# A change to a kernel

A Trainium2 kernel in Tile for eight cores. Each change is traced through the code before it is run; then its result is given, and at the end why.

## The inputs

From the reference program:

~~~python
kernel_name = 'mk_flamingo_gated_d1_seqx_r2_763abb'
~~~

The reference program's inputs, by name, type and shape, before any split over the cores:

~~~text
x: bfloat16 [16, 256, 2048]
ctx_1024: bfloat16 [16, 256, 512]
g_xattn: bfloat16 [1]
g_ffn: bfloat16 [1]
L0_xattn_Wq: bfloat16 [256, 256]
L0_xattn_Wk: bfloat16 [256, 256]
L0_xattn_Wv: bfloat16 [256, 256]
L0_xattn_Wskip: bfloat16 [256, 256]
L0_ffn_lora_A: bfloat16 [8, 16, 2048]
L0_ffn_lora_B: bfloat16 [8, 2048, 16]
L0_ffn_W: bfloat16 [2048, 2048]
L0_ffn_bias: bfloat16 [2048]
L0_ffn_lora_weights: bfloat16 [8]
~~~

## The kernel

This version passes the check below.

~~~python
import concourse.bass as bass
import concourse.tile as tile
from concourse import mybir
from concourse.libnrt import PhysicalAddress, get_dma_mask_from_physical, logical_to_physical_core_id
ALL = ("core_a", "core_b", "hbm")
BF = mybir.dt.bfloat16
F32 = mybir.dt.float32
ACT = mybir.ActivationFunctionType
ALU = mybir.AluOpType
AX = mybir.AxisListType
def input_shard_spec():
    return {
        "x": (ALL, None, None),
        "ctx_1024": (ALL, None, None),
        "L0_ffn_W": (ALL, None),
        "L0_ffn_lora_B": (None, ALL, None),
    }
def _phys(logical, node):
    return logical_to_physical_core_id(logical, node & 1, trn_type="TRN2")
def kernel(tc, ins, outs):
    nc = tc.nc
    out = outs[0]
    x, ctx = ins["x"], ins["ctx_1024"]
    P, N, M, C = 128, 2048, 512, 256
    NT, NCH = N // P, 4
    GROUPS = [list(range(8))]
    LO, HI = 2.0 ** -100, 2.0 ** 100
    QUARTERS = tuple((512 * k, 512) for k in range(4))
    PIECES = {(0, 0): QUARTERS, (0, 1): QUARTERS, (1, 0): QUARTERS,
              (1, 1): QUARTERS[:1] + tuple((256 * k, 256) for k in range(2, 8))}
    OWN = {k: {1: ((0, 1024),), 3: ((1024, 1024),)} for k in ((0, 0), (0, 1), (1, 0))}
    OWN[1, 1] = {2: ((0, 1024),), 5: ((1024, 768),), 6: ((1024 + 768, 256),)}
    from contextlib import ExitStack
    with ExitStack() as st:
        cst = st.enter_context(tc.sbuf_pool(name="cst", bufs=1))
        wrk = st.enter_context(tc.sbuf_pool(name="wrk", bufs=2))
        ps = st.enter_context(tc.psum_pool(name="ps", bufs=2))
        early = tc.sbuf_pool(name="early", bufs=1)
        ear = early.__enter__()
        xs = [[cst.tile([P, N], BF, name=f"xs{b}{t}") for t in range(2)] for b in range(2)]
        cx = [cst.tile([P, 2, M], BF, name=f"cx{b}") for b in range(2)]
        wq = ear.tile([P, 4, 2, C], BF, name="wq")
        small = cst.tile([P, 2], BF, name="small")
        Wsh = ear.tile([P, 2, N], BF, name="Wsh")
        la = ear.tile([P, N], BF, name="la")
        lb = ear.tile([P, 2, 8, 16], BF, name="lb")
        lw = ear.tile([8, 1], BF, name="lw")
        bb = cst.tile([P, N], BF, name="bb")
        def wload(eng, i, k):
            eng.dma_start(out=wq[:, i], in_=ins["L0_xattn_" + k][:, :].rearrange("(t p) c -> p t c", p=P))
        nc.gpsimd.dma_start(out=small[:, 0:1], in_=ins["g_xattn"][:].partition_broadcast(P))
        nc.gpsimd.dma_start(out=small[:, 1:2], in_=ins["g_ffn"][:].partition_broadcast(P))
        nc.gpsimd.dma_start(out=lw[:], in_=ins["L0_ffn_lora_weights"][:].rearrange("(n a) -> n a", a=1))
        for k in range(2):
            sl = slice(k * 1024, (k + 1) * 1024)
            nc.sync.dma_start(out=xs[0][0][:, sl], in_=x[0, 0:P, sl])
            nc.scalar.dma_start(out=xs[0][1][:, sl], in_=x[0, P:2 * P, sl])
        wload(nc.sync, 0, "Wq")
        wload(nc.scalar, 1, "Wk")
        nc.scalar.dma_start(out=cx[0][:], in_=ctx[0, :, :].rearrange("(t p) m -> p t m", p=P))
        wload(nc.sync, 2, "Wv")
        wload(nc.sync, 3, "Wskip")
        nc.sync.dma_start(out=Wsh[:], in_=ins["L0_ffn_W"][:, :].rearrange("(t p) n -> p t n", p=P))
        nc.sync.dma_start(out=la[:], in_=ins["L0_ffn_lora_A"][:, :, :].rearrange("n r d -> (n r) d"))
        for t in range(2):
            nc.sync.dma_start(out=lb[:, t], in_=ins["L0_ffn_lora_B"][:, t * P:(t + 1) * P, :].rearrange("n p r -> p n r"))
        nc.sync.dma_start(out=xs[1][0][:], in_=x[1, 0:P, :])
        nc.sync.dma_start(out=cx[1][:], in_=ctx[1, :, :].rearrange("(t p) m -> p t m", p=P))
        nc.sync.dma_start(out=xs[1][1][:], in_=x[1, P:2 * P, :])
        nc.sync.dma_start(out=bb[:], in_=ins["L0_ffn_bias"][:].partition_broadcast(P))
        identf = cst.tile([P, P], F32, name="identf")
        nc.gpsimd.memset(identf[:], 1.0)
        nc.gpsimd.affine_select(out=identf[:], in_=identf[:], compare_op=ALU.is_equal, fill=0.0, base=0,
                                pattern=[[-1, P]], channel_multiplier=1)
        ident = cst.tile([P, P], BF, name="ident")
        nc.gpsimd.tensor_copy(ident[:], identf[:])
        eye2 = cst.tile([P, 2, C], BF, name="eye2")
        nc.gpsimd.memset(eye2[:], 0.0)
        for t in range(2):
            nc.gpsimd.tensor_copy(eye2[:, t, t * P:(t + 1) * P], identf[:])
        nhalf = cst.tile([P, 2], F32, name="nhalf")
        nc.gpsimd.memset(nhalf[:], -0.5)
        onesc = cst.tile([P, 1], BF, name="onesc")
        nc.gpsimd.memset(onesc[:], 1.0)
        VT = [cst.tile([P, 4, C + 2], BF, name=f"VT{b}") for b in range(2)]
        for b in range(2):
            nc.gpsimd.memset(VT[b][:, :, C:C + 2], 1.0)
        th = cst.tile([P, 2], F32, name="th")
        nc.scalar.activation(th[:], nhalf[:], ACT.Exp)
        nc.scalar.activation(th[:], small[:, 0:2], ACT.Tanh)
        tx, tf = th[:, 0:1], th[:, 1:2]
        sel = ear.tile([8, P], BF, name="sel")
        nc.gpsimd.memset(sel[:], 2.0)
        nc.gpsimd.affine_select(out=sel[:], in_=sel[:], compare_op=ALU.is_ge, fill=0.0, base=0,
                                pattern=[[1, P]], channel_multiplier=-16)
        nc.gpsimd.affine_select(out=sel[:], in_=sel[:], compare_op=ALU.is_ge, fill=0.0, base=15,
                                pattern=[[-1, P]], channel_multiplier=16)
        zeros = ear.tile([P, 512], BF, name="zeros")
        nc.vector.memset(zeros[:], 0.0)
        def warm_up():
            pz = ps.tile([P, 512], F32, name="pz", tag="sk")
            for _ in range(12):
                nc.tensor.matmul(pz[:], zeros[:, 0:P], zeros[:], start=True, stop=True)
        AT = cst.tile([P, 2, C], BF, name="AT")
        wvT = cst.tile([P, 2, C], BF, name="wvT")
        wsT = cst.tile([P, 2, C], F32, name="wsT")
        def prep_keys_weight():
            pa = ps.tile([P, 2, 512], F32, name="pa", tag="e")
            for h in range(2):
                for t in range(2):
                    nc.tensor.matmul(pa[:, h, 0:C], wq[:, 1, t, h * P:(h + 1) * P], wq[:, 0, t, :], start=(t == 0), stop=(t == 1))
            nc.scalar.activation(AT[:], pa[:, :, 0:C], ACT.Copy, scale=1.0 / 16.0)
        def prep_weight(i, dst):
            pv = ps.tile([P, 2, C], BF, name="pv", tag="sk")
            for h in range(2):
                for t in range(2):
                    nc.tensor.transpose(pv[:, h, t * P:(t + 1) * P], wq[:, i, t, h * P:(h + 1) * P], ident[:])
            nc.scalar.activation(dst[:], pv[:], ACT.Identity, scale=tx)
        st1 = cst.tile([P, 4, 4, 6], F32, name="st1")
        mv = cst.tile([P, 4, 2], F32, name="mv")
        rr = cst.tile([P, 4], F32, name="rr")
        S = [cst.tile([P, 2, C], BF, name=f"S{b}") for b in range(2)]
        Kr = [cst.tile([P, 2, M], BF, name=f"Kr{b}") for b in range(2)]
        def prep_values(b):
            pv = ps.tile([P, 4, C], F32, name="pvv", tag="e")
            for mt in range(4):
                for h in range(2):
                    nc.tensor.matmul(pv[:, mt, :], cx[b][:, h, mt * P:(mt + 1) * P], wvT[:, h, :], start=(h == 0), stop=(h == 1))
            nc.scalar.copy(VT[b][:, :, 0:C], pv[:])
        def bn(b, t, k):
            nc.vector.bn_stats(st1[:, b * 2 + t, k, :], xs[b][t][:, k * 512:(k + 1) * 512])
        def rstd(b, t):
            i = b * 2 + t
            nc.vector.bn_aggr(mv[:, i, :], st1[:, i, :, :].rearrange("p a b -> p (a b)"))
            nc.vector.tensor_scalar(rr[:, i:i + 1], mv[:, i, 1:2], 1e-5, None, ALU.add)
            nc.gpsimd.tensor_tensor(rr[:, i:i + 1], rr[:, i:i + 1], nhalf[:, 0:1], ALU.pow)
        def centre(b, t):
            i = b * 2 + t
            nc.vector.tensor_scalar(xs[b][t][:], xs[b][t][:], mv[:, i, 0:1], None, ALU.subtract)
        def stats(b, t):
            for k in range(4):
                bn(b, t, k)
            rstd(b, t)
            centre(b, t)
        def prep_keys(b, t):
            i = b * 2 + t
            pk = ps.tile([P, M], F32, name="pk", tag="acc")
            for h in range(2):
                nc.tensor.matmul(pk[:], AT[:, h, t * P:(t + 1) * P], cx[b][:, h, :], start=(h == 0), stop=(h == 1))
            nc.scalar.activation(Kr[b][:, t, :], pk[:], ACT.Identity, scale=rr[:, i:i + 1])
        def prep_skip(b, t):
            i = b * 2 + t
            nc.vector.scalar_tensor_tensor(S[b][:, t, :], wsT[:, t, :], rr[:, i:i + 1], eye2[:, t, :], ALU.mult, ALU.add)
        Wt = cst.tile([P, 8, NT * C], BF, name="Wt")
        Wl = ear.tile([P, NT, C], BF, name="Wl")
        bT = ear.tile([P, C], BF, name="bT")
        sums = ear.tile([P, 3], F32, name="sums")
        nmean = ear.tile([P, 3], F32, name="nmean")
        junk = ear.tile([P, N], BF, name="junk")
        def ffn_sums():
            for t in range(2):
                nc.vector.tensor_scalar(junk[:], Wsh[:, t, :], 1.0, 0.0, ALU.mult, ALU.add, accum_out=sums[:, t:t + 1])
            nc.vector.tensor_scalar(junk[:], la[:], 1.0, 0.0, ALU.mult, ALU.add, accum_out=sums[:, 2:3])
            nc.vector.tensor_scalar(nmean[:], sums[:], 1.0 / N, None, ALU.mult)
        def ffn_centre():
            for t in range(2):
                nc.vector.tensor_scalar(Wsh[:, t, :], Wsh[:, t, :], nmean[:, t:t + 1], None, ALU.subtract)
            return nc.vector.tensor_scalar(la[:], la[:], nmean[:, 2:3], None, ALU.subtract).ins
        def ffn_lora():
            pb = ps.tile([P, C], BF, name="pb", tag="acc")
            for t in range(2):
                nc.tensor.transpose(pb[:, t * P:(t + 1) * P], lb[:, t].rearrange("p n r -> p (n r)"), ident[:])
            pq = ps.tile([P, 1], F32, name="pq", tag="sk")
            nc.tensor.matmul(pq[:], sel[:], lw[:], start=True, stop=True)
            coef = ear.tile([P, 1], F32, name="coef")
            nc.vector.tensor_copy(coef[:], pq[:])
            nc.vector.tensor_scalar(bT[:], pb[:], coef[:], None, ALU.mult)
        def prep_ffn(k0, k1):
            for k in range(k0, k1, 4):
                pw = ps.tile([P, 4, C], F32, name="pw", tag="e")
                for j in range(4):
                    sl = slice((k + j) * P, (k + j + 1) * P)
                    nc.tensor.matmul(pw[:, j, :], la[:, sl], bT[:], start=True, stop=False)
                    for t in range(2):
                        nc.tensor.matmul(pw[:, j, t * P:(t + 1) * P], Wsh[:, t, sl], ident[:], start=False, stop=(t == 1))
                nc.scalar.copy(Wl[:, k:k + 2, :], pw[:, 0:2, :])
                nc.vector.tensor_copy(Wl[:, k + 2:k + 4, :], pw[:, 2:4, :])
        def bias_rows():
            nc.vector.tensor_scalar(bb[:], bb[:], tf, None, ALU.mult)
        x1T = [cst.tile([P, NT, C], BF, name=f"x1T{b}") for b in range(2)]
        cnt = cst.tile([P, 2], F32, name="cnt")
        cntb = cst.tile([P, 2], BF, name="cntb")
        tot = cst.tile([1, 1], F32, name="tot")
        good = cst.tile([1, 1], mybir.dt.int32, name="good")
        RI = [cst.tile([P, NT], F32, name=f"RI{b}") for b in range(2)]
        def scores(b, ch):
            PT = wrk.tile([P, 4, 512], BF, name="PT")
            for m2 in range(2):
                e = ps.tile([P, 2, 512], F32, name="e", tag="e")
                for j in range(2):
                    for h in range(2):
                        nc.tensor.matmul(e[:, j, :], Kr[b][:, h, (2 * m2 + j) * P:(2 * m2 + j + 1) * P],
                                         xs[b][h][:, ch * 512:(ch + 1) * 512], start=(h == 0), stop=(h == 1))
                nc.scalar.activation(PT[:, 2 * m2:2 * m2 + 2, :], e[:], ACT.Exp)
            return PT
        def values(b, ch, PT):
            for j0 in (0, 2):
                sk = ps.tile([P, 2, C], F32, name="sk", tag="sk")
                for j in range(2):
                    sl = slice((ch * 4 + j0 + j) * P, (ch * 4 + j0 + j + 1) * P)
                    for h in range(2):
                        nc.tensor.matmul(sk[:, j, :], xs[b][h][:, sl], S[b][:, h, :], start=(h == 0), stop=(h == 1))
                for j in range(2):
                    nt = ch * 4 + j0 + j
                    acc = ps.tile([P, C + 1], F32, name="acc", tag="acc")
                    for mt in range(4):
                        nc.tensor.matmul(acc[:], PT[:, mt, (j0 + j) * P:(j0 + j + 1) * P], VT[b][:, mt, 0:C + 1],
                                         start=(mt == 0), stop=(mt == 3))
                    nc.vector.reciprocal(RI[b][:, nt:nt + 1], acc[:, C:C + 1])
                    tmp = wrk.tile([P, C], F32, name="tmp")
                    nc.scalar.activation(tmp[:], acc[:, 0:C], ACT.Identity, scale=RI[b][:, nt:nt + 1])
                    nc.vector.tensor_tensor(x1T[b][:, nt, :], sk[:, j, :], tmp[:], ALU.add)
        def flag(b):
            a = wrk.tile([P, NT], F32, name="fa")
            nc.vector.tensor_scalar(a[:], RI[b][:], LO, None, ALU.is_ge)
            nc.vector.scalar_tensor_tensor(a[:], RI[b][:], HI, a[:], ALU.is_le, ALU.mult, accum_out=cnt[:, b:b + 1])
        def flags():
            pc = ps.tile([1, 2], F32, name="pc", tag="e")
            nc.tensor.matmul(pc[:], onesc[:], cntb[:], start=True, stop=True)
            two = wrk.tile([1, 2], F32, name="two")
            nc.vector.tensor_scalar(two[:], pc[:], 1.0, 0.0, ALU.mult, ALU.add, accum_out=tot[:])
            nc.vector.tensor_copy(good[:], tot[:])
        def exact_attention(b):
            for nt in range(NT):
                sl = slice(nt * P, (nt + 1) * P)
                pe = ps.tile([P, M], F32, name="pe", tag="e")
                for h in range(2):
                    nc.tensor.matmul(pe[:], xs[b][h][:, sl], Kr[b][:, h, :], start=(h == 0), stop=(h == 1))
                nm = wrk.tile([P, 1], F32, name="nm")
                nc.vector.tensor_reduce(nm[:], pe[:], op=ALU.max, axis=AX.X, negate=True)
                p = wrk.tile([P, M], BF, name="p")
                rs = wrk.tile([P, 1], F32, name="rs")
                nc.scalar.activation(p[:], pe[:], ACT.Exp, bias=nm[:], accum_out=rs[:])
                ri = wrk.tile([P, 1], F32, name="ri")
                nc.vector.reciprocal(ri[:], rs[:])
                nc.vector.tensor_scalar(p[:], p[:], ri[:], None, ALU.mult)
                pt = ps.tile([P, 4, P], BF, name="pt", tag="acc")
                for mt in range(4):
                    nc.tensor.transpose(pt[:, mt, :], p[:, mt * P:(mt + 1) * P], ident[:])
                pts = wrk.tile([P, 4, P], BF, name="pts")
                nc.vector.tensor_copy(pts[:], pt[:])
                ac = ps.tile([P, C], F32, name="ac", tag="sk")
                for h in range(2):
                    nc.tensor.matmul(ac[:], xs[b][h][:, sl], S[b][:, h, :], start=(h == 0), stop=False)
                for mt in range(4):
                    nc.tensor.matmul(ac[:], pts[:, mt, :], VT[b][:, mt, 0:C], start=False, stop=(mt == 3))
                nc.scalar.copy(x1T[b][:, nt, :], ac[:])
        st2 = cst.tile([P, 4, 4, 6], F32, name="st2")
        mv2 = cst.tile([P, 4, 2], F32, name="mv2")
        s2 = cst.tile([P, 4], F32, name="s2")
        def ln2(b, t):
            i = b * 2 + t
            for k in range(4):
                pr = ps.tile([P, 512], BF, name="pr", tag="acc")
                for j in range(4):
                    nc.tensor.transpose(pr[:, j * P:(j + 1) * P], x1T[b][:, k * 4 + j, t * P:(t + 1) * P], ident[:])
                nc.vector.bn_stats(st2[:, i, k, :], pr[:])
                nc.vector.scalar_tensor_tensor(xs[b][t][:, k * 512:(k + 1) * 512], pr[:], mv[:, i, 0:1],
                                               bb[:, k * 512:(k + 1) * 512], ALU.add, ALU.add)
            nc.vector.bn_aggr(mv2[:, i, :], st2[:, i, :, :].rearrange("p a b -> p (a b)"))
            nc.vector.tensor_scalar(s2[:, i:i + 1], mv2[:, i, 1:2], 1e-5, None, ALU.add)
            if b:
                nc.scalar.activation(s2[:, i:i + 1], s2[:, i:i + 1], ACT.Sqrt)
                nc.vector.reciprocal(s2[:, i:i + 1], s2[:, i:i + 1])
            else:
                nc.gpsimd.tensor_tensor(s2[:, i:i + 1], s2[:, i:i + 1], nhalf[:, 0:1], ALU.pow)
            nc.vector.tensor_tensor(s2[:, i:i + 1], s2[:, i:i + 1], tf, ALU.mult)
        obs = {}
        def ffn_mm(b, t, c0, n, pf=None):
            if pf is None:
                pf = ps.tile([P, n], F32, name="pf", tag="sk")
            oc = c0 // 512
            for kt in range(NT):
                rhs = (Wt[:, 2 * oc:2 * oc + 2, kt * C:(kt + 1) * C] if n == 512 else
                       Wt[:, c0 // C, kt * C + c0 % C:kt * C + c0 % C + n])
                nc.tensor.matmul(pf[:], x1T[b][:, kt, t * P:(t + 1) * P], rhs, start=(kt == 0), stop=(kt == NT - 1))
            return pf
        def ffn_out(b, t, c0, n, pf):
            i = b * 2 + t
            if (b, t, c0 // 1024) not in obs:
                obs[b, t, c0 // 1024] = cst.tile([P, 1024], BF, name=f"ob{t}{c0 // 1024}", tag=f"ob{t}{c0 // 1024}")
            nc.vector.scalar_tensor_tensor(obs[b, t, c0 // 1024][:, c0 % 1024:c0 % 1024 + n], pf[:], s2[:, i:i + 1],
                                           xs[b][t][:, c0:c0 + n], ALU.mult, ALU.add)
        def ffn(b, t, oc, parts=(512,)):
            c0 = oc * 512
            for n in parts:
                ffn_out(b, t, c0, n, ffn_mm(b, t, c0, n))
                c0 += n
        def gather(b, t, land):
            def piece(c0, n):
                return obs[b, t, c0 // 1024][:, c0 % 1024:c0 % 1024 + n]
            rows = out[:, :, :].rearrange("(q b) c n -> b c q n", b=2)[b, t * P:(t + 1) * P]
            pieces = PIECES[b, t]
            with tc.collective(replica_groups=GROUPS, shared_outs=[land[:]], sems=len(pieces), stream=f"g{b}{t}") as cc:
                for arm in tc.SwitchCoreId([mybir.EngineType.Pool, mybir.EngineType.SP], n=256):
                    r = arm.logical % 8
                    l0 = arm.logical - r
                    if r:
                        tgt = PhysicalAddress.from_phys(_phys(l0, arm.node_id_4))
                        mask = get_dma_mask_from_physical(arm.pa.phys, tgt.phys)
                        for i, (c0, n) in enumerate(pieces):
                            cc.remote_dma(land[:, r - 1, c0:c0 + n], piece(c0, n), remote_sem=cc.sems[i],
                                          pid=tgt.pnc, routing_id=tgt.rid, dma_engine_mask=mask)
                    else:
                        cc.wait_entry_barrier(synchronizes=[land[:]])
                        inc = sum(bin(get_dma_mask_from_physical(_phys(l0 + q, arm.node_id_4), arm.pa.phys)).count("1")
                                  for q in range(1, 8))
                        for i, (c0, n) in enumerate(pieces):
                            for c1, m in OWN[b, t].get(i, ()):
                                nc.sync.dma_start(out=rows[:, 0, c1:c1 + m], in_=piece(c1, m))
                            cc.wait_inc(cc.sems[i], inc, acquire=[land[:, :, c0:c0 + n]])
                            nc.sync.dma_start(out=rows[:, 1:8, c0:c0 + n], in_=land[:, :, c0:c0 + n])
        PT = [[None] * NCH for _ in range(2)]
        ET = mybir.EngineType
        with tc.manual_schedule(engines={ET.PE, ET.Activation, ET.DVE}):
            warm_up()
            prep_keys_weight()
            prep_weight(2, wvT)
            for k in (0, 1):
                for t in range(2):
                    bn(0, t, 2 * k)
                    bn(0, t, 2 * k + 1)
                    if k:
                        rstd(0, t)
            centre(0, 0)
            centre(0, 1)
            prep_keys(0, 0)
            prep_keys(0, 1)
            prep_values(0)
            prep_weight(3, wsT)
            prep_skip(0, 0)
            prep_skip(0, 1)
            PT[0][0] = scores(0, 0)
            ffn_sums()
            PT[0][1] = scores(0, 1)
            values(0, 0, PT[0][0])
            ffn_lora()
            centred = ffn_centre()
            PT[0][2] = scores(0, 2)
            prep_ffn(0, 16)
        values(0, 1, PT[0][1])
        with tc.collective(replica_groups=GROUPS, shared_outs=[Wt[:]], sems=1) as cc:
            inc = cc.remote_dma_broadcast_einops(Wt[:], Wl[:].rearrange("p k c -> p (k c)"), remote_sem=cc.sems[0],
                                                 repeat="R p f -> S p R f")
            cc.wait_inc(cc.sems[0], inc, acquire=[Wt[:]])
        with tc.issue_after(centred):
            stats(1, 0)
        PT[0][3] = scores(0, 3)
        values(0, 2, PT[0][2])
        with tc.issue_after(centred):
            stats(1, 1)
        for t in range(2):
            prep_keys(1, t)
            prep_skip(1, t)
        prep_values(1)
        PT[1][0] = scores(1, 0)
        values(0, 3, PT[0][3])
        flag(0)
        with tc.issue_after(centred):
            bias_rows()
        early.__exit__(None, None, None)
        lpool = st.enter_context(tc.sbuf_pool(name="lpool", bufs=1))
        land = [lpool.tile([P, 7, N], BF, name=f"land{t}") for t in range(2)]
        for ch in range(NCH):
            if ch + 1 < NCH:
                PT[1][ch + 1] = scores(1, ch + 1)
            values(1, ch, PT[1][ch])
        flag(1)
        nc.vector.tensor_copy(cntb[:], cnt[:])
        ln2(0, 0)
        ffn(0, 0, 0)
        flags()
        ffn(0, 0, 1, parts=(256, 256))
        v = nc.values_load(good[0:1, 0:1], min_val=0, max_val=2 * N)
        with tc.If(v < 2 * N):
            nc.sync.dma_start(out=xs[0][0][:], in_=x[0, 0:P, :])
            centre(0, 0)
            for b in range(2):
                exact_attention(b)
            ln2(0, 0)
            ffn(0, 0, 0)
            ffn(0, 0, 1)
        ffn(0, 0, 2)
        ln2(0, 1)
        ffn(0, 0, 3)
        ln2(1, 0)
        gather(0, 0, land[0])
        for oc in range(4):
            ffn(0, 1, oc)
            if oc == 1:
                ln2(1, 1)
        gather(0, 1, land[1])
        for oc in range(4):
            ffn(1, 0, oc)
        gather(1, 0, land[0])
        for oc in range(4):
            ffn(1, 1, oc, parts=(512,) if oc == 0 else (256, 256))
        gather(1, 1, land[1])
~~~

## The check

Each version is built for the chip and then run in the instruction-level simulator with its race detector on. The run must end, and the outputs must be finite and agree with the reference within bounds. A version can fail by a data race, a semaphore race, a deadlock, NaN or inf, wrong values, a read of memory that it has not written, or a refusal by the build. The simulator fills memory that was never written with NaN and refuses most reads of bytes that still belong to an earlier tile. Tile gives a tile its slot at its first write; tiles of one tag take their slots in the order in which the code first writes them, while other ready work may be reordered; a deadlock over slots is found when the kernel is built.

## Change 1, to the kernel above

~~~diff
--- before.py
+++ after.py
@@ -25,20 +25,18 @@
     NT, NCH = N // P, 4
     GROUPS = [list(range(8))]
     LO, HI = 2.0 ** -100, 2.0 ** 100
-    QUARTERS = tuple((512 * k, 512) for k in range(4))
-    PIECES = {(0, 0): QUARTERS, (0, 1): QUARTERS, (1, 0): QUARTERS,
-              (1, 1): QUARTERS[:1] + tuple((256 * k, 256) for k in range(2, 8))}
-    OWN = {k: {1: ((0, 1024),), 3: ((1024, 1024),)} for k in ((0, 0), (0, 1), (1, 0))}
-    OWN[1, 1] = {2: ((0, 1024),), 5: ((1024, 768),), 6: ((1024 + 768, 256),)}
     from contextlib import ExitStack
     with ExitStack() as st:
         cst = st.enter_context(tc.sbuf_pool(name="cst", bufs=1))
-        wrk = st.enter_context(tc.sbuf_pool(name="wrk", bufs=2))
         ps = st.enter_context(tc.psum_pool(name="ps", bufs=2))
-        early = tc.sbuf_pool(name="early", bufs=1)
+        midp, wrkp = tc.sbuf_pool(name="mid", bufs=1), tc.sbuf_pool(name="wrk", bufs=2)
+        mid, wrk = midp.__enter__(), wrkp.__enter__()
+        early = tc.sbuf_pool(name="early", bufs=1, side="right")
         ear = early.__enter__()
+        psep = tc.psum_pool(name="pse", bufs=2)
+        pse = psep.__enter__()
         xs = [[cst.tile([P, N], BF, name=f"xs{b}{t}") for t in range(2)] for b in range(2)]
-        cx = [cst.tile([P, 2, M], BF, name=f"cx{b}") for b in range(2)]
+        cx = [mid.tile([P, 2, M], BF, name=f"cx{b}") for b in range(2)]
         wq = ear.tile([P, 4, 2, C], BF, name="wq")
         small = cst.tile([P, 2], BF, name="small")
         Wsh = ear.tile([P, 2, N], BF, name="Wsh")
@@ -68,13 +66,13 @@
         nc.sync.dma_start(out=cx[1][:], in_=ctx[1, :, :].rearrange("(t p) m -> p t m", p=P))
         nc.sync.dma_start(out=xs[1][1][:], in_=x[1, P:2 * P, :])
         nc.sync.dma_start(out=bb[:], in_=ins["L0_ffn_bias"][:].partition_broadcast(P))
-        identf = cst.tile([P, P], F32, name="identf")
+        identf = mid.tile([P, P], F32, name="identf")
         nc.gpsimd.memset(identf[:], 1.0)
         nc.gpsimd.affine_select(out=identf[:], in_=identf[:], compare_op=ALU.is_equal, fill=0.0, base=0,
                                 pattern=[[-1, P]], channel_multiplier=1)
         ident = cst.tile([P, P], BF, name="ident")
         nc.gpsimd.tensor_copy(ident[:], identf[:])
-        eye2 = cst.tile([P, 2, C], BF, name="eye2")
+        eye2 = mid.tile([P, 2, C], BF, name="eye2")
         nc.gpsimd.memset(eye2[:], 0.0)
         for t in range(2):
             nc.gpsimd.tensor_copy(eye2[:, t, t * P:(t + 1) * P], identf[:])
@@ -82,7 +80,7 @@
         nc.gpsimd.memset(nhalf[:], -0.5)
         onesc = cst.tile([P, 1], BF, name="onesc")
         nc.gpsimd.memset(onesc[:], 1.0)
-        VT = [cst.tile([P, 4, C + 2], BF, name=f"VT{b}") for b in range(2)]
+        VT = [mid.tile([P, 4, C + 2], BF, name=f"VT{b}") for b in range(2)]
         for b in range(2):
             nc.gpsimd.memset(VT[b][:, :, C:C + 2], 1.0)
         th = cst.tile([P, 2], F32, name="th")
@@ -101,11 +99,11 @@
             pz = ps.tile([P, 512], F32, name="pz", tag="sk")
             for _ in range(12):
                 nc.tensor.matmul(pz[:], zeros[:, 0:P], zeros[:], start=True, stop=True)
-        AT = cst.tile([P, 2, C], BF, name="AT")
-        wvT = cst.tile([P, 2, C], BF, name="wvT")
-        wsT = cst.tile([P, 2, C], F32, name="wsT")
+        AT = mid.tile([P, 2, C], BF, name="AT")
+        wvT = mid.tile([P, 2, C], BF, name="wvT")
+        wsT = mid.tile([P, 2, C], F32, name="wsT")
         def prep_keys_weight():
-            pa = ps.tile([P, 2, 512], F32, name="pa", tag="e")
+            pa = pse.tile([P, 2, 512], F32, name="pa", tag="e")
             for h in range(2):
                 for t in range(2):
                     nc.tensor.matmul(pa[:, h, 0:C], wq[:, 1, t, h * P:(h + 1) * P], wq[:, 0, t, :], start=(t == 0), stop=(t == 1))
@@ -119,10 +117,10 @@
         st1 = cst.tile([P, 4, 4, 6], F32, name="st1")
         mv = cst.tile([P, 4, 2], F32, name="mv")
         rr = cst.tile([P, 4], F32, name="rr")
-        S = [cst.tile([P, 2, C], BF, name=f"S{b}") for b in range(2)]
-        Kr = [cst.tile([P, 2, M], BF, name=f"Kr{b}") for b in range(2)]
+        S = [mid.tile([P, 2, C], BF, name=f"S{b}") for b in range(2)]
+        Kr = [mid.tile([P, 2, M], BF, name=f"Kr{b}") for b in range(2)]
         def prep_values(b):
-            pv = ps.tile([P, 4, C], F32, name="pvv", tag="e")
+            pv = pse.tile([P, 4, C], F32, name="pvv", tag="e")
             for mt in range(4):
                 for h in range(2):
                     nc.tensor.matmul(pv[:, mt, :], cx[b][:, h, mt * P:(mt + 1) * P], wvT[:, h, :], start=(h == 0), stop=(h == 1))
@@ -151,8 +149,8 @@
         def prep_skip(b, t):
             i = b * 2 + t
             nc.vector.scalar_tensor_tensor(S[b][:, t, :], wsT[:, t, :], rr[:, i:i + 1], eye2[:, t, :], ALU.mult, ALU.add)
-        Wt = cst.tile([P, 8, NT * C], BF, name="Wt")
-        Wl = ear.tile([P, NT, C], BF, name="Wl")
+        Wl = mid.tile([P, 7, 8, P], BF, name="Wl")
+        WtA = cst.tile([P, 8, 4 * 1024], BF, name="WtA")
         bT = ear.tile([P, C], BF, name="bT")
         sums = ear.tile([P, 3], F32, name="sums")
         nmean = ear.tile([P, 3], F32, name="nmean")
@@ -177,14 +175,22 @@
             nc.vector.tensor_scalar(bT[:], pb[:], coef[:], None, ALU.mult)
         def prep_ffn(k0, k1):
             for k in range(k0, k1, 4):
-                pw = ps.tile([P, 4, C], F32, name="pw", tag="e")
+                pw = pse.tile([P, 4, C], F32, name="pw", tag="e")
                 for j in range(4):
                     sl = slice((k + j) * P, (k + j + 1) * P)
                     nc.tensor.matmul(pw[:, j, :], la[:, sl], bT[:], start=True, stop=False)
                     for t in range(2):
                         nc.tensor.matmul(pw[:, j, t * P:(t + 1) * P], Wsh[:, t, sl], ident[:], start=False, stop=(t == 1))
-                nc.scalar.copy(Wl[:, k:k + 2, :], pw[:, 0:2, :])
-                nc.vector.tensor_copy(Wl[:, k + 2:k + 4, :], pw[:, 2:4, :])
+                for eng, a in ((nc.scalar.copy, 0), (nc.vector.tensor_copy, 2)):
+                    kk = k % 8 + a
+                    dst = Wl[:, 0:6:5, kk:kk + 2, :] if k < 8 else Wl[:, 2:4, kk:kk + 2, :]
+                    eng(dst.rearrange("p h k o -> p k h o"), pw[:, a:a + 2, :].rearrange("p k (h o) -> p k h o", h=2))
+                if k == 4:
+                    nc.vector.tensor_tensor(Wl[:, 1], Wl[:, 5], Wl[:, 0], ALU.subtract)
+        def block_sums():
+            nc.vector.tensor_tensor(Wl[:, 4], Wl[:, 3], Wl[:, 1], ALU.subtract)
+            nc.vector.tensor_tensor(Wl[:, 5], Wl[:, 3], Wl[:, 5], ALU.subtract)
+            nc.vector.tensor_tensor(Wl[:, 6], Wl[:, 2], Wl[:, 4], ALU.subtract)
         def bias_rows():
             nc.vector.tensor_scalar(bb[:], bb[:], tf, None, ALU.mult)
         x1T = [cst.tile([P, NT, C], BF, name=f"x1T{b}") for b in range(2)]
@@ -196,7 +202,7 @@
         def scores(b, ch):
             PT = wrk.tile([P, 4, 512], BF, name="PT")
             for m2 in range(2):
-                e = ps.tile([P, 2, 512], F32, name="e", tag="e")
+                e = pse.tile([P, 2, 512], F32, name="e", tag="e")
                 for j in range(2):
                     for h in range(2):
                         nc.tensor.matmul(e[:, j, :], Kr[b][:, h, (2 * m2 + j) * P:(2 * m2 + j + 1) * P],
@@ -225,7 +231,7 @@
             nc.vector.tensor_scalar(a[:], RI[b][:], LO, None, ALU.is_ge)
             nc.vector.scalar_tensor_tensor(a[:], RI[b][:], HI, a[:], ALU.is_le, ALU.mult, accum_out=cnt[:, b:b + 1])
         def flags():
-            pc = ps.tile([1, 2], F32, name="pc", tag="e")
+            pc = ps.tile([1, 2], F32, name="pc", tag="acc")
             nc.tensor.matmul(pc[:], onesc[:], cntb[:], start=True, stop=True)
             two = wrk.tile([1, 2], F32, name="two")
             nc.vector.tensor_scalar(two[:], pc[:], 1.0, 0.0, ALU.mult, ALU.add, accum_out=tot[:])
@@ -233,12 +239,12 @@
         def exact_attention(b):
             for nt in range(NT):
                 sl = slice(nt * P, (nt + 1) * P)
-                pe = ps.tile([P, M], F32, name="pe", tag="e")
+                pe = ps.tile([P, M], F32, name="pe", tag="acc")
                 for h in range(2):
                     nc.tensor.matmul(pe[:], xs[b][h][:, sl], Kr[b][:, h, :], start=(h == 0), stop=(h == 1))
                 nm = wrk.tile([P, 1], F32, name="nm")
                 nc.vector.tensor_reduce(nm[:], pe[:], op=ALU.max, axis=AX.X, negate=True)
-                p = wrk.tile([P, M], BF, name="p")
+                p = wrk.tile([P, M], BF, name="p", tag="tmp")
                 rs = wrk.tile([P, 1], F32, name="rs")
                 nc.scalar.activation(p[:], pe[:], ACT.Exp, bias=nm[:], accum_out=rs[:])
                 ri = wrk.tile([P, 1], F32, name="ri")
@@ -247,7 +253,7 @@
                 pt = ps.tile([P, 4, P], BF, name="pt", tag="acc")
                 for mt in range(4):
                     nc.tensor.transpose(pt[:, mt, :], p[:, mt * P:(mt + 1) * P], ident[:])
-                pts = wrk.tile([P, 4, P], BF, name="pts")
+                pts = wrk.tile([P, 4, P], BF, name="pts", tag="tmp")
                 nc.vector.tensor_copy(pts[:], pt[:])
                 ac = ps.tile([P, C], F32, name="ac", tag="sk")
                 for h in range(2):
@@ -258,68 +264,98 @@
         st2 = cst.tile([P, 4, 4, 6], F32, name="st2")
         mv2 = cst.tile([P, 4, 2], F32, name="mv2")
         s2 = cst.tile([P, 4], F32, name="s2")
-        def ln2(b, t):
-            i = b * 2 + t
-            for k in range(4):
-                pr = ps.tile([P, 512], BF, name="pr", tag="acc")
-                for j in range(4):
-                    nc.tensor.transpose(pr[:, j * P:(j + 1) * P], x1T[b][:, k * 4 + j, t * P:(t + 1) * P], ident[:])
-                nc.vector.bn_stats(st2[:, i, k, :], pr[:])
-                nc.vector.scalar_tensor_tensor(xs[b][t][:, k * 512:(k + 1) * 512], pr[:], mv[:, i, 0:1],
-                                               bb[:, k * 512:(k + 1) * 512], ALU.add, ALU.add)
+        def ln2_unit(b, t, k):
+            i = b * 2 + t
+            pr = ps.tile([P, 512], BF, name="pr", tag="acc")
+            for j in range(4):
+                nc.tensor.transpose(pr[:, j * P:(j + 1) * P], x1T[b][:, k * 4 + j, t * P:(t + 1) * P], ident[:])
+            nc.vector.bn_stats(st2[:, i, k, :], pr[:])
+            nc.vector.scalar_tensor_tensor(xs[b][t][:, k * 512:(k + 1) * 512], pr[:], mv[:, i, 0:1],
+                                           bb[:, k * 512:(k + 1) * 512], ALU.add, ALU.add)
+        def ln2_scale(b, t):
+            i = b * 2 + t
             nc.vector.bn_aggr(mv2[:, i, :], st2[:, i, :, :].rearrange("p a b -> p (a b)"))
             nc.vector.tensor_scalar(s2[:, i:i + 1], mv2[:, i, 1:2], 1e-5, None, ALU.add)
-            if b:
-                nc.scalar.activation(s2[:, i:i + 1], s2[:, i:i + 1], ACT.Sqrt)
-                nc.vector.reciprocal(s2[:, i:i + 1], s2[:, i:i + 1])
+            nc.scalar.activation(s2[:, i:i + 1], s2[:, i:i + 1], ACT.Sqrt)
+            nc.vector.reciprocal(s2[:, i:i + 1], s2[:, i:i + 1])
+            nc.vector.tensor_tensor(s2[:, i:i + 1], s2[:, i:i + 1], tf, ALU.mult)
+        def ln2(b, t):
+            for k in range(4):
+                ln2_unit(b, t, k)
+            ln2_scale(b, t)
+        SB = [None, None]
+        def sums_12(b):
+            h = x1T[b]
+            nc.vector.tensor_tensor(SB[b][:, 0], h[:, 0:8, P:C], h[:, 8:16, P:C], ALU.add)
+            nc.vector.tensor_tensor(SB[b][:, 1], SB[b][:, 0], h[:, 0:8, 0:P], ALU.subtract)
+        def sums_34(b):
+            h = x1T[b]
+            nc.vector.tensor_tensor(SB[b][:, 2], h[:, 8:16, 0:P], SB[b][:, 1], ALU.subtract)
+            nc.vector.tensor_tensor(h[:, 0:8, P:C], h[:, 0:8, 0:P], h[:, 0:8, P:C], ALU.subtract)
+        SLOT = {1: 0, 2: 2, 3: 3, 4: 6, 5: 1, 6: 4, 7: 5}
+        U = {}
+        def left(b, p, kt):
+            if p in (3, 5, 6):
+                return SB[b][:, {3: 2, 5: 0, 6: 1}[p], kt, :]
+            r, hi = {1: (0, 0), 2: (1, 0), 4: (1, 1), 7: (0, 1)}[p]
+            return x1T[b][:, 8 * r + kt, hi * P:(hi + 1) * P]
+        def product(blk, p):
+            b, q0, nq = blk
+            pool, tag = {1: (psf, "a"), 2: (ps, "sk"), 5: (psf, "c"), 6: (psf, "a"), 7: (psf, "c"), 3: (ps, "sk"), 4: (psf, "a")}[p]
+            bank = pool.tile([P, nq * P], F32, name="fp", tag=tag)
+            s0 = SLOT[p]
+            W = WtA[:, q0:q0 + nq, s0 * 1024:(s0 + 1) * 1024] if s0 < 4 else WtB[:, q0:q0 + nq, (s0 - 4) * 1024:(s0 - 3) * 1024]
+            for kt in range(8):
+                nc.tensor.matmul(bank[:], left(b, p, kt), W[:, :, kt * P:(kt + 1) * P], start=(kt == 0), stop=(kt == 7))
+            def add(t, h, src):
+                i = b * 2 + t
+                o = xs[b][t][:, q0 * C:(q0 + nq) * C].rearrange("p (q h o) -> p h q o", h=2, o=P)[:, h]
+                nc.vector.scalar_tensor_tensor(o, src[:].rearrange("p (q o) -> p q o", o=P), s2[:, i:i + 1], o, ALU.mult, ALU.add)
+            if p == 1:
+                U[blk] = cst.tile([P, nq * P], F32, name="u", tag="u", bufs=2)
+                nc.scalar.copy(U[blk][:], bank[:])
+                add(0, 0, U[blk])
+            elif p == 2:
+                add(0, 0, bank)
+            elif p == 5:
+                add(0, 1, bank)
+                add(1, 1, bank)
+            elif p == 6:
+                nc.vector.tensor_tensor(U[blk][:], U[blk][:], bank[:], ALU.add)
+                add(0, 1, U[blk])
+            elif p == 7:
+                nc.vector.tensor_tensor(U[blk][:], U[blk][:], bank[:], ALU.add)
+                add(1, 1, U[blk])
+                add(1, 0, U[blk])
+            elif p == 3:
+                add(0, 1, bank)
             else:
-                nc.gpsimd.tensor_tensor(s2[:, i:i + 1], s2[:, i:i + 1], nhalf[:, 0:1], ALU.pow)
-            nc.vector.tensor_tensor(s2[:, i:i + 1], s2[:, i:i + 1], tf, ALU.mult)
-        obs = {}
-        def ffn_mm(b, t, c0, n, pf=None):
-            if pf is None:
-                pf = ps.tile([P, n], F32, name="pf", tag="sk")
-            oc = c0 // 512
-            for kt in range(NT):
-                rhs = (Wt[:, 2 * oc:2 * oc + 2, kt * C:(kt + 1) * C] if n == 512 else
-                       Wt[:, c0 // C, kt * C + c0 % C:kt * C + c0 % C + n])
-                nc.tensor.matmul(pf[:], x1T[b][:, kt, t * P:(t + 1) * P], rhs, start=(kt == 0), stop=(kt == NT - 1))
-            return pf
-        def ffn_out(b, t, c0, n, pf):
-            i = b * 2 + t
-            if (b, t, c0 // 1024) not in obs:
-                obs[b, t, c0 // 1024] = cst.tile([P, 1024], BF, name=f"ob{t}{c0 // 1024}", tag=f"ob{t}{c0 // 1024}")
-            nc.vector.scalar_tensor_tensor(obs[b, t, c0 // 1024][:, c0 % 1024:c0 % 1024 + n], pf[:], s2[:, i:i + 1],
-                                           xs[b][t][:, c0:c0 + n], ALU.mult, ALU.add)
-        def ffn(b, t, oc, parts=(512,)):
-            c0 = oc * 512
-            for n in parts:
-                ffn_out(b, t, c0, n, ffn_mm(b, t, c0, n))
-                c0 += n
-        def gather(b, t, land):
-            def piece(c0, n):
-                return obs[b, t, c0 // 1024][:, c0 % 1024:c0 % 1024 + n]
-            rows = out[:, :, :].rearrange("(q b) c n -> b c q n", b=2)[b, t * P:(t + 1) * P]
-            pieces = PIECES[b, t]
-            with tc.collective(replica_groups=GROUPS, shared_outs=[land[:]], sems=len(pieces), stream=f"g{b}{t}") as cc:
+                add(1, 0, bank)
+        def products(blk, ps_):
+            for p in ps_:
+                product(blk, p)
+        def gather(b, name, base, pieces, own, lands):
+            rows = [out[:, :, :].rearrange("(q b) c n -> b c q n", b=2)[b, t * P:(t + 1) * P] for t in range(2)]
+            with tc.collective(replica_groups=GROUPS, shared_outs=[a[:] for a in lands], sems=len(pieces), stream=name) as cc:
                 for arm in tc.SwitchCoreId([mybir.EngineType.Pool, mybir.EngineType.SP], n=256):
                     r = arm.logical % 8
                     l0 = arm.logical - r
                     if r:
                         tgt = PhysicalAddress.from_phys(_phys(l0, arm.node_id_4))
                         mask = get_dma_mask_from_physical(arm.pa.phys, tgt.phys)
-                        for i, (c0, n) in enumerate(pieces):
-                            cc.remote_dma(land[:, r - 1, c0:c0 + n], piece(c0, n), remote_sem=cc.sems[i],
+                        for i, (t, c0, n) in enumerate(pieces):
+                            cc.remote_dma(lands[t][:, r - 1, c0 - base:c0 - base + n], xs[b][t][:, c0:c0 + n], remote_sem=cc.sems[i],
                                           pid=tgt.pnc, routing_id=tgt.rid, dma_engine_mask=mask)
                     else:
-                        cc.wait_entry_barrier(synchronizes=[land[:]])
+                        cc.wait_entry_barrier(synchronizes=[a[:] for a in lands])
                         inc = sum(bin(get_dma_mask_from_physical(_phys(l0 + q, arm.node_id_4), arm.pa.phys)).count("1")
                                   for q in range(1, 8))
-                        for i, (c0, n) in enumerate(pieces):
-                            for c1, m in OWN[b, t].get(i, ()):
-                                nc.sync.dma_start(out=rows[:, 0, c1:c1 + m], in_=piece(c1, m))
-                            cc.wait_inc(cc.sems[i], inc, acquire=[land[:, :, c0:c0 + n]])
-                            nc.sync.dma_start(out=rows[:, 1:8, c0:c0 + n], in_=land[:, :, c0:c0 + n])
+                        for i, (t, c0, n) in enumerate(pieces):
+                            for t1, c1, m in own.get(i, ()):
+                                nc.sync.dma_start(out=rows[t1][:, 0, c1:c1 + m], in_=xs[b][t1][:, c1:c1 + m])
+                            land = lands[t][:, :, c0 - base:c0 - base + n]
+                            cc.wait_inc(cc.sems[i], inc, acquire=[land])
+                            nc.sync.dma_start(out=rows[t][:, 1:8, c0:c0 + n], in_=land)
         PT = [[None] * NCH for _ in range(2)]
         ET = mybir.EngineType
         with tc.manual_schedule(engines={ET.PE, ET.Activation, ET.DVE}):
@@ -348,11 +384,19 @@
             centred = ffn_centre()
             PT[0][2] = scores(0, 2)
             prep_ffn(0, 16)
+        block_sums()
         values(0, 1, PT[0][1])
-        with tc.collective(replica_groups=GROUPS, shared_outs=[Wt[:]], sems=1) as cc:
-            inc = cc.remote_dma_broadcast_einops(Wt[:], Wl[:].rearrange("p k c -> p (k c)"), remote_sem=cc.sems[0],
-                                                 repeat="R p f -> S p R f")
-            cc.wait_inc(cc.sems[0], inc, acquire=[Wt[:]])
+        early.__exit__(None, None, None)
+        wtb = st.enter_context(tc.sbuf_pool(name="wtb", bufs=1, side="right"))
+        WtB = wtb.tile([P, 8, 3 * 1024], BF, name="WtB")
+        with tc.collective(replica_groups=GROUPS, shared_outs=[WtA[:], WtB[:]], sems=2) as cc:
+            for k, (a, z, dst) in enumerate(((0, 4, WtA), (4, 7, WtB))):
+                inc = cc.remote_dma_broadcast_einops(dst[:], Wl[:, a:z].rearrange("p s k o -> p (s k o)"), remote_sem=cc.sems[k],
+                                                     repeat="R p f -> S p R f")
+                if k == 0:
+                    inc0 = inc
+            cc.wait_inc(cc.sems[0], inc0, acquire=[WtA[:]])
+            cc.wait_inc(cc.sems[1], inc, acquire=[WtB[:]])
         with tc.issue_after(centred):
             stats(1, 0)
         PT[0][3] = scores(0, 3)
@@ -368,41 +412,71 @@
         flag(0)
         with tc.issue_after(centred):
             bias_rows()
-        early.__exit__(None, None, None)
-        lpool = st.enter_context(tc.sbuf_pool(name="lpool", bufs=1))
-        land = [lpool.tile([P, 7, N], BF, name=f"land{t}") for t in range(2)]
+        SB[0] = cst.tile([P, 3, 8, P], BF, name="SB0")
+        units = [(0, k) for k in range(4)] + [(1, k) for k in range(2)]
         for ch in range(NCH):
+            for _ in range(2):
+                if units:
+                    ln2_unit(0, *units.pop(0))
             if ch + 1 < NCH:
                 PT[1][ch + 1] = scores(1, ch + 1)
+            if ch == 3:
+                ln2_scale(0, 0)
+                sums_12(0)
             values(1, ch, PT[1][ch])
+        psep.__exit__(None, None, None)
+        psf = st.enter_context(tc.psum_pool(name="psf", bufs=2))
         flag(1)
         nc.vector.tensor_copy(cntb[:], cnt[:])
-        ln2(0, 0)
-        ffn(0, 0, 0)
+        b0 = [(0, 4 * g, 4) for g in range(2)]
+        product(b0[0], 1)
         flags()
-        ffn(0, 0, 1, parts=(256, 256))
+        ln2_unit(0, 1, 2)
+        ln2_unit(0, 1, 3)
+        ln2_scale(0, 1)
+        products(b0[0], (2, 5))
         v = nc.values_load(good[0:1, 0:1], min_val=0, max_val=2 * N)
         with tc.If(v < 2 * N):
-            nc.sync.dma_start(out=xs[0][0][:], in_=x[0, 0:P, :])
-            centre(0, 0)
+            for t in range(2):
+                nc.sync.dma_start(out=xs[0][t][:], in_=x[0, t * P:(t + 1) * P, :])
+                centre(0, t)
             for b in range(2):
                 exact_attention(b)
             ln2(0, 0)
-            ffn(0, 0, 0)
-            ffn(0, 0, 1)
-        ffn(0, 0, 2)
-        ln2(0, 1)
-        ffn(0, 0, 3)
+            ln2(0, 1)
+            sums_12(0)
+            products(b0[0], (1, 2, 5))
+        sums_34(0)
+        products(b0[1], (1, 2, 5))
+        wrkp.__exit__(None, None, None)
+        midp.__exit__(None, None, None)
+        lpool = st.enter_context(tc.sbuf_pool(name="lpool", bufs=1))
+        land = [lpool.tile([P, 7, 1024], BF, name=f"land{t}") for t in range(3)]
+        SB[1] = SB[0]
+        def full(b, g, k):
+            c0 = 1024 * g
+            gather(b, f"g{b}{g}", c0, [(t, c0 + 512 * i, 512) for t in range(2) for i in range(2)],
+                   {1: [(0, c0, 1024)], 3: [(1, c0, 1024)]}, [land[k % 3], land[(k + 1) % 3]])
+        products(b0[0], (6, 3, 7))
         ln2(1, 0)
-        gather(0, 0, land[0])
-        for oc in range(4):
-            ffn(0, 1, oc)
-            if oc == 1:
-                ln2(1, 1)
-        gather(0, 1, land[1])
-        for oc in range(4):
-            ffn(1, 0, oc)
-        gather(1, 0, land[0])
-        for oc in range(4):
-            ffn(1, 1, oc, parts=(512,) if oc == 0 else (256, 256))
-        gather(1, 1, land[1])
+        product(b0[1], 6)
+        product(b0[0], 4)
+        full(0, 0, 0)
+        ln2(1, 1)
+        products(b0[1], (7, 3))
+        b1 = (1, 0, 4)
+        sums_12(1)
+        product(b1, 1)
+        product(b0[1], 4)
+        full(0, 1, 2)
+        sums_34(1)
+        products(b1, (2, 6, 5, 7, 3))
+        last = [(1, 4, 2), (1, 6, 1), (1, 7, 1)]
+        product(b1, 4)
+        full(1, 0, 4)
+        for blk in last:
+            products(blk, (1, 2, 6, 5, 7, 3, 4))
+        parts = [(1024, 512), (1536, 256), (1792, 256)]
+        gather(1, "g11", 1024, [(t, c0, n) for c0, n in parts for t in range(2)],
+               {2: [(t, 1024, 512) for t in range(2)], 4: [(t, 1536, 256) for t in range(2)], 5: [(0, 1792, 256), (1, 1792, 256)]},
+               [land[0], land[1]])
~~~

### Trace

1. The diff, in order.
 - Pools: `PIECES`/`OWN` go; `mid` and `wrk` on the left, `early` on the right, `pse` in PSUM for tag `e`.
 - cx, identf, eye2, VT, AT, wvT, wsT, S, Kr and Wl move to `mid`. Wl becomes [P,7,8,P]. Wt splits into WtA (4 slots) and WtB (3 slots).
 - `prep_ffn` scatters its results into Wl blocks; `block_sums` is new.
 - `pc` and `pe` go to tag `acc`; `p` and `pts` go to tag `tmp`.
 - `ln2` is split into units, and s2 always uses Sqrt plus reciprocal.
 - `ffn` becomes `product`, with SB, `U` (tag `u`, bufs=2) and in-place adds into xs.
 - `gather` sends xs slices through three landing tiles.
 - The main body interleaves these and redoes products inside `tc.If`.

2. PSUM space. `ps` holds tags `sk` and `acc`, 2 slots of one bank each: 4 banks. `pse` holds `e`, 4*256*4 = 4096 bytes, two slots: 4 banks. Total 8. `psep.__exit__` precedes `psf`, whose tags `a` and `c` take 4 banks. It fits.

3. SBUF space, bytes per partition.
 - cst: xs 16384, bb 4096, ident 256, st1+st2 768, WtA 65536, x1T 16384, SB0 6144, U 2*2048 = 4096, small tiles about 550. Sum about 114214.
 - mid: cx 4096, identf 512, eye2 1024, VT 4128, AT 1024, wvT 1024, wsT 2048, S 2048, Kr 4096, Wl 14336. Sum 34336.
 - wrk: PT 8192, tmp 2048, about 400 small. Sum about 10640.
 - WtB: 8*3072*2 = 49152.
 - Total about 208342. The Trainium skill's SBUF page gives about 208 KiB usable, 212992 bytes. About 4.6 KB remains. Later `land` is 3*14336 = 43008 in place of mid+wrk (44976). It fits.

4. Weight blocks. For k = 0 and 4, `Wl[:, 0:6:5, kk:kk+2, :]` selects slots 0 and 5: B11 and B12. For k = 8 and 12, kk is 0 or 4 plus a, and slots 2 and 3 receive B21 and B22. At k == 4 all eight rows of slots 0 and 5 are written, then slot 1 = B12-B11 = T1. `block_sums`: slot 4 = B22-T1 = T2; slot 5 = B22-B12 = T3; slot 6 = B21-T2 = -T4. Each source is read before it is overwritten. All seven slots are written before the broadcast.

5. Left operands. SB0 = A21+A22, SB1 = SB0-A11, SB2 = A12-SB1, and x1T[0:8, P:C] becomes A11-A21. SLOT maps products 1..7 to B11, B21, B22, -T4, T1, T2, T3. Adds: C11 = P1+P2; C12 = P5+(P1+P6)+P3; C21 = (P1+P6+P7)+P4 with the negated T4; C22 = P5+(P1+P6+P7). This is the Winograd scheme with correct signs.

6. Operand rules. `bank` is [P,512] F32, one bank. The rhs `WtA[:, q0:q0+4, ...]` gives 4*128 = 512 columns. Every vector op has at most one PSUM input. No GpSimd op touches PSUM. These close.

7. Is S3 written into x1T before a fallback reads the original? The If body rebuilds x1T fully through `exact_attention`, then `sums_12(0)`. `sums_34(0)` follows the If on both paths. P5 uses SB0 only. Closed by that order.

8. Fallback inputs. By the If, xs[0][0] and xs[0][1] have both gone through `ln2_unit`. The If reloads both and centres both. S, Kr and VT are in `mid`, which is exited after the If. The `tmp` tag needs p, pts, p(next); p's last reader is its transposes, before p(next). No cycle.

9. Is there a U tile for each later read? Before the If, `product(b0[0], 1)` executes `U[blk] = cst.tile([P, nq * P], F32, name="u", tag="u", bufs=2)` and `nc.scalar.copy(U[blk][:], bank[:])`; call this tile u1. Its only reader is `add(0, 0, U[blk])`.
 Inside the If, `products(b0[0], (1, 2, 5))` runs the same Python lines while the kernel is built. It allocates u2 and rebinds `U[(0,0,4)]` to u2, whichever way the branch goes at run time. u2's only first write, the scalar copy, lies inside the If.

10. After the If, `products(b0[0], (6, 3, 7))` runs `nc.vector.tensor_tensor(U[blk][:], U[blk][:], bank[:], ALU.add)`, with `U[blk]` = u2. If `good` is 4096, `v < 2 * N` is false and the body is skipped. Then u2 has never been written, and P1 sits in u1. The old code guarded its analogous table with `if (b, t, c0 // 1024) not in obs`; no such guard stands here.

11. Is the branch taken on the drawn inputs? The flag counts RI values between 2^-100 and 2^100: 128*16*2 = 4096 for ordinary softmax sums. A fallback needs a sum of exponentials outside that range. The scores have normalised rows and a 1/16 factor, so skipping is the expected path; the input distribution itself is not printed.

12. Could u2's slot happen to hold P1? Tag `u` has two slots. u1 takes one; u2 may take the other, whose bytes were never written, or u1's slot if it is already free. In the second case the bytes still belong to u1 at run time, since u2's first write was skipped. Either way the read at P6 is not covered by a write to u2. A coincidence of slots would supply the right bits only if the ownership check did not object.

13. Remaining places. SB[1] = SB[0]: `sums_12(1)` follows product 3 of b0[1], SB's last read by batch 0. Gathers use land pairs (0,1), (2,0), (1,2), (0,1), each pair named in the `shared_outs` of its own collective. The pieces lie within 1024 columns of `base`: the last is 1792-1024+256 = 1024. WtB reuses the region of `early` only after its pool exit, and the collective names WtB in `shared_outs`. Third `u` tile: u1 is finished, so a slot is free; b1's tile comes after product 7 of both earlier blocks. No deadlock appears.

14. Weighing: space, algebra, PSUM and the gather order close. The fault in steps 9 to 12 lies on the expected path and depends on no timing: P6 of the first block reads a tile written only in a skipped branch. The forecast is a read of unwritten or foreign bytes.

Verdict before the run: it reads memory that it has not written, or goes out of bounds (chance of passing: 12 in 100).

### Result

The version read memory that it had not written, or went out of bounds.

~~~text
concourse.bass_interp.WorkerFailure: Worker process crashed during simulation: 1 (exit code 1), 3 (exit code 1), 4 (exit code 1), 6 (exit code 1), 7 (exit code 1), 8 (exit code 1)
Worker 1 raised RuntimeError: Attempt to read data for sbuf tensor u_1914 (id: 263) accessed memory that's uninitialized
(The other workers' errors are in this exception's `raised`, and on stderr.)
~~~

## Trying a fix

Steps 9 and 10 found this. The message's `u_1914` is a tile named `u`, by those steps the u2 that `U[blk]` names after the skipped If. A repair can keep one tile per block: allocate only when `blk` is missing, so the redone product 1 rewrites u1.

~~~diff
--- before.py
+++ after.py
@@ -313,5 +313,6 @@
                 nc.vector.scalar_tensor_tensor(o, src[:].rearrange("p (q o) -> p q o", o=P), s2[:, i:i + 1], o, ALU.mult, ALU.add)
             if p == 1:
-                U[blk] = cst.tile([P, nq * P], F32, name="u", tag="u", bufs=2)
+                if blk not in U:
+                    U[blk] = cst.tile([P, nq * P], F32, name="u", tag="u", bufs=2)
                 nc.scalar.copy(U[blk][:], bank[:])
                 add(0, 0, U[blk])
~~~

Product 1 before the If now fills the same tile that products 6 and 7 read, and the If only overwrites it. Tag `u` never has more than two live blocks: (0, 0, 4) ends at its product 7, before (1, 0, 4) starts. Space shrinks or stays. The remaining risks are faults that the crash hid: the repeated bf16 roundings of the in-place adds into `xs`, and the landing tiles shared between gathers. The weight algebra closes, so a pass is more likely. Chance of passing: 80 in 100.

The patched version passed the check.

The run confirms that with one `u` tile per block the check passes; the patched version was not run on a chip. The patch cures the fault, because P6 now reads the tile that product 1 filled before the If. It gives up no part of the change, and no other helper on the printed lines needs the same guard. With the body skipped, the redone products inside the If were built but not exercised.

## Why change 1 failed

The rule comes from the code: Python binds a table entry while the kernel is built, whichever way the chip branches. Before the change, `if (b, t, c0 // 1024) not in obs` kept one tile for the calls before and inside the If.

On a chip (not run), the second tile in another slot holds stale bytes in place of P1. `add(0, 1, ...)`, `add(1, 1, ...)` and `add(1, 0, ...)` would then carry wrong values into three output blocks, so the harm is real.

The trace in hindsight. The forecast was right, and by the real cause. Steps 9 and 10 decided it, and they hold. Recounted: 113664 + 550 = 114214 bytes for `cst`, 34336 for `mid`, 208342 in total, and flags of 4096.

The result bears on step 11, where the input distribution was not printed: a skipped branch is what leaves the tile unwritten. On the doubt in step 12 it points to a slot never written, since the message says uninitialized and does not speak of another tile's bytes; it does not print the slot. Step 14's second form, NaN in the output, did not come first. The patched version passed, which supports the space, algebra and gather steps in the simulator.

To carry over. When a helper that allocates a tile and stores it in a Python table is called both before and inside a `tc.If`, check which tile the table names after the If, and whether that tile is written when the body is skipped.
